# Tail of the weighted-mean kernel: two by-row tail blocks in one buffer, ring-only lane sums reduced straight to SBUF, half-width by-row matmuls, scratch GpSimd op removed

A Trainium2 kernel in raw Bass, reviewed for correctness before it was run.

## The reference

~~~python
import numpy as np
import jax
import jax.numpy as jnp
def _softmax(x, axis=-1):
    return jax.nn.softmax(x, axis=axis)
def _gelu(x):
    return jax.nn.gelu(x, approximate=True)
def _silu(x):
    return jax.nn.silu(x)
def _sigmoid(x):
    return jax.nn.sigmoid(x)
def _layernorm(x, axis=-1, eps=1e-05):
    m = jnp.mean(x, axis=axis, keepdims=True)
    v = jnp.var(x, axis=axis, keepdims=True)
    return (x - m) / jnp.sqrt(v + eps)
def _scatter_add(tgt, idx, src, axis=0):
    return tgt.at[idx].add(src)
def _segment_sum(src, seg, n):
    return jax.ops.segment_sum(src, seg, n)
kernel_name = 'mk_rec_standalone_d1_rec_r8_7617a6'
def setup_inputs(seed: int=0):
    np.random.seed(seed)
    _w = jnp.asarray
    def _rec_inputs():
        import jax
        import jax.numpy as jnp
        _rk = jax.random.key(seed)
        r_inputs = jax.random.uniform(jax.random.fold_in(_rk, 1), (512, 12500), jnp.float32, 0.0, 1)
        return r_inputs
    r_inputs = _rec_inputs()
    def _L0_rec_setup():
        import jax, jax.numpy as jnp
        import numpy as np
        BATCH = 256
        BUCKETS = 12500
        DIM = 64
        key = jax.random.key(seed)
        k1, k2 = jax.random.split(key)
        inputs = jax.random.uniform(k1, (BATCH, BUCKETS), dtype=jnp.float32)
        embeddings = jax.random.normal(k2, (BUCKETS, DIM), dtype=jnp.float32)
        return {'inputs': inputs, 'embeddings': embeddings}
    _L0_rec_all = _L0_rec_setup()
    _L0_rec_in = {k: v for k, v in _L0_rec_all.items() if k in ('embeddings',)}
    del _L0_rec_all
    return {'r_inputs': r_inputs, 'L0_rec_embeddings': _L0_rec_in['embeddings']}
def reference(r_inputs, L0_rec_embeddings):
    import jax
    import jax.numpy as jnp
    def _L0_rec_ref(inputs, embeddings):
        import jax, jax.numpy as jnp
        import numpy as np
        BATCH = 256
        BUCKETS = 12500
        DIM = 64
        out = jnp.matmul(inputs, embeddings)
        s = jnp.sum(inputs, axis=-1, keepdims=True)
        out = jnp.where(s > 0, out / s, jnp.zeros_like(out))
        return out
    y = _L0_rec_ref(r_inputs, L0_rec_embeddings)
    return y
_drawn_inputs = setup_inputs
def setup_inputs(seed=0):
    import zlib
    import numpy as np
    out = dict(_drawn_inputs(seed))
    spreads = {}
    factors = {}
    for name, (base, spread) in spreads.items():
        noise = np.random.default_rng([zlib.crc32(name.encode()), seed]).standard_normal(out[name].shape)
        drawn = base * np.exp(spread * noise) if base else spread * noise
        out[name] = jnp.asarray(drawn.astype(out[name].dtype))
    for name, factor in factors.items():
        out[name] = (out[name] * factor).astype(out[name].dtype)
    return out
~~~

## The kernel before

This version passed the check below.

~~~python
from contextlib import ExitStack
import concourse.bass as bass
from concourse import mybir
ALU = mybir.AluOpType
AX = mybir.AxisListType
F32 = mybir.dt.float32
U32 = mybir.dt.uint32
P = 128
ROWS = 512
BUCKETS = 12500
DIM = 64
WIDTH = ROWS + DIM
TILES = P // DIM
TILE_ROWS = ROWS // TILES
GROUPS = ROWS // P
TILE_GROUPS = GROUPS // TILES
CHUNKS = 4
SLOTS = 4
BLOCK = CHUNKS * P
BLOCKS = BUCKETS // BLOCK
HEAD = BUCKETS - BLOCKS * BLOCK
HEAD_CHUNKS = [HEAD - P, P]
LAST = BLOCKS - 1
SPLIT = LAST - 1
ROUNDS = LAST // SLOTS
WIDE = ROUNDS * SLOTS + 1
assert LAST == ROUNDS * SLOTS + 3 and 0 < HEAD_CHUNKS[0] <= P and GROUPS == TILES * TILE_GROUPS
def weighted_mean_kernel(nc, packed, out):
    def block_source(first_bucket):
        return packed[bass.ds(first_bucket, BLOCK), :].rearrange("(p c) f -> p c f", c=CHUNKS)
    with ExitStack() as ctx:
        def sb(name, shape, dt=F32):
            return ctx.enter_context(nc.sbuf_tensor(name, shape, dt))
        def psum(name, shape):
            return ctx.enter_context(nc.psum_tensor(name, shape, F32))
        def sem(name):
            return ctx.enter_context(nc.semaphore(name))
        ring = sb("ring", [P, SLOTS, CHUNKS, WIDTH])
        head = sb("head", [P, len(HEAD_CHUNKS), WIDTH])
        last = sb("last", [P, CHUNKS, WIDTH + 1])
        identity = sb("identity", [P, DIM])
        turned_in = sb("turned_in", [P, TILE_ROWS])
        lane_sum = sb("lane_sum", [P, ROWS])
        inverse = sb("inverse", [P, GROUPS])
        positive = sb("positive", [P, GROUPS], U32)
        quotient = sb("quotient", [P, GROUPS, DIM])
        result = sb("result", [P, GROUPS, DIM])
        lane_acc = psum("lane_acc", [P, CHUNKS, ROWS])
        lane_fold = psum("lane_fold", [P, ROWS])
        products = psum("products", [P, ROWS])
        by_row = psum("by_row", [P, TILES, ROWS])
        groups = by_row[:, :, 0:TILE_GROUPS * (DIM + 1)].rearrange("p t (h w) -> p t h w", w=DIM + 1)
        row_sum = groups[:, :, :, DIM]
        head_loaded = [sem(f"head_loaded{i}") for i in range(len(HEAD_CHUNKS))]
        slot_loaded = [sem(f"slot_loaded{s}") for s in range(SLOTS)]
        split_loaded = [sem(f"split_loaded{c}") for c in range(CHUNKS)]
        last_loaded = [sem(f"last_loaded{c}") for c in range(CHUNKS)]
        slot_used = [sem(f"slot_used{s}") for s in range(SLOTS)]
        sums_cleared = sem("sums_cleared")
        head_added = sem("head_added")
        block_added = sem("block_added")
        folded = sem("folded")
        identity_step = sem("identity_step")
        ones_set = sem("ones_set")
        scr_sem = sem("scr_sem"); scr = sb("scr", [P, 512])
        result_cleared = sem("result_cleared")
        products_done = sem("products_done")
        products_copied = sem("products_copied")
        rows_done = sem("rows_done")
        finish_step = sem("finish_step")
        out_stored = sem("out_stored")
        block = ctx.enter_context(nc.Block())
        @block.sync
        def _(sp):
            at = 0
            for i, n in enumerate(HEAD_CHUNKS):
                sp.dma_start(head[0:n, i, :], packed[at:at + n, :]).then_inc(head_loaded[i], 16)
                at += n
            for s in range(SLOTS):
                sp.dma_start(ring[:, s], block_source(HEAD + s * BLOCK)).then_inc(slot_loaded[s], 16)
            with sp.Fori(1, ROUNDS) as r:
                for s in range(SLOTS):
                    sp.wait_ge(slot_used[s], r * 2)
                    sp.dma_start(ring[:, s], block_source((r * SLOTS + s) * BLOCK + HEAD)).then_inc(slot_loaded[s], 16)
            for b in range(ROUNDS * SLOTS, LAST):
                s = b % SLOTS
                sp.wait_ge(slot_used[s], ROUNDS * 2)
                if b < SPLIT:
                    sp.dma_start(ring[:, s], block_source(HEAD + b * BLOCK)).then_inc(slot_loaded[s], 16)
                else:
                    for c in range(CHUNKS):
                        sp.dma_start(ring[:, s, c], block_source(HEAD + b * BLOCK)[:, c]).then_inc(split_loaded[c], 16)
            for c in range(CHUNKS):
                sp.dma_start(last[:, c, 0:WIDTH], block_source(HEAD + LAST * BLOCK)[:, c]).then_inc(last_loaded[c], 16)
            sp.wait_ge(finish_step, 4)
            sp.dma_start(out[:, :, :], result[:, :, :]).then_inc(out_stored, 16)
            sp.wait_ge(out_stored, 16)
        @block.tensor
        def _(pe):
            def multiply(chunk, start=False, stop=False):
                for t in range(TILES):
                    mm = nc.tensor.matmul(products[DIM * t:DIM * (t + 1), 0:TILE_ROWS], chunk[:, ROWS:WIDTH],
                                          chunk[:, TILE_ROWS * t:TILE_ROWS * (t + 1)], start=start, stop=stop)
                return mm
            def add_by_row(held, streamed, first_column, stop=False):
                for g in range(GROUPS):
                    mm = nc.tensor.matmul(groups[:, g // TILE_GROUPS, g % TILE_GROUPS, first_column:],
                                          held[:, P * g:P * (g + 1)], streamed, start=False, stop=stop,
                                          skip_group_check=True)
                return mm
            for i, n in enumerate(HEAD_CHUNKS):
                pe.wait_ge(head_loaded[i], 16)
                multiply(head[0:n, i, :], start=(i == 0))
            with pe.Fori(0, ROUNDS) as r:
                for s in range(SLOTS):
                    pe.wait_ge(slot_loaded[s], (r + 1) * 16)
                    for c in range(CHUNKS):
                        mm = multiply(ring[:, s, c, :])
                    mm.then_inc(slot_used[s], 1)
            for b in range(ROUNDS * SLOTS, LAST):
                s = b % SLOTS
                if b < SPLIT:
                    pe.wait_ge(slot_loaded[s], (ROUNDS + 1) * 16)
                for c in range(CHUNKS):
                    if b == SPLIT:
                        pe.wait_ge(split_loaded[c], 16)
                    mm = multiply(ring[:, s, c, :], stop=(b == SPLIT and c == CHUNKS - 1))
            mm.then_inc(products_done, 1)
            pe.wait_ge(identity_step, 1 + TILES)
            pe.wait_ge(products_copied, 1)
            for g in range(GROUPS):
                t, h = g // TILE_GROUPS, g % TILE_GROUPS
                lanes = slice(DIM * t, DIM * (t + 1))
                nc.tensor.matmul(groups[:, t, h, 0:DIM], turned_in[lanes, P * h:P * (h + 1)], identity[lanes, :],
                                 is_transpose=True, start=(h == 0), stop=False, skip_group_check=True)
            pe.wait_ge(ones_set, 1)
            for c in range(CHUNKS):
                if c == CHUNKS - 1:
                    pe.wait_ge(folded, 1 + 2 * CHUNKS)
                    add_by_row(lane_sum, last[:, 0, WIDTH:], DIM)
                pe.wait_ge(last_loaded[c], 16)
                mm = add_by_row(last[:, c, :], last[:, c, ROWS:], 0, stop=(c == CHUNKS - 1))
            mm.then_inc(rows_done, 1)
        @block.vector
        def _(dve):
            def add_block(s, adds):
                nc.vector.tensor_tensor(lane_acc[:, :, :], ring[:, s, :, 0:ROWS], lane_acc[:, :, :],
                                        ALU.add).then_inc(block_added, 1)
                dve.wait_ge(block_added, adds)
                dve.sem_inc(slot_used[s], 1)
            nc.vector.memset(lane_acc[:, :, :], 0.0).then_inc(sums_cleared, 1)
            dve.wait_ge(sums_cleared, 1)
            for i, n in enumerate(HEAD_CHUNKS):
                dve.wait_ge(head_loaded[i], 16)
                nc.vector.tensor_tensor(lane_acc[0:n, i, :], head[0:n, i, 0:ROWS], lane_acc[0:n, i, :],
                                        ALU.add).then_inc(head_added, 1)
            dve.wait_ge(head_added, len(HEAD_CHUNKS))
            with dve.Fori(0, ROUNDS) as r:
                for s in range(SLOTS):
                    dve.wait_ge(slot_loaded[s], (r + 1) * 16)
                    add_block(s, r * SLOTS + s + 1)
            for b in range(ROUNDS * SLOTS, WIDE):
                dve.wait_ge(slot_loaded[b % SLOTS], (ROUNDS + 1) * 16)
                add_block(b % SLOTS, b + 1)
            nc.vector.tensor_reduce(lane_fold[:, :], lane_acc[:, :, :].rearrange("p c r -> p r c"), AX.X,
                                    ALU.add).then_inc(folded, 1)
            folds = 1
            for b in range(WIDE, LAST):
                for c in range(CHUNKS):
                    if b == SPLIT:
                        dve.wait_ge(split_loaded[c], 16)
                    elif c == 0:
                        dve.wait_ge(slot_loaded[b % SLOTS], (ROUNDS + 1) * 16)
                    dve.wait_ge(folded, folds)
                    to = lane_sum if b == SPLIT and c == CHUNKS - 1 else lane_fold
                    nc.vector.tensor_tensor(to[:, :], ring[:, b % SLOTS, c, 0:ROWS], lane_fold[:, :],
                                            ALU.add).then_inc(folded, 1)
                    folds += 1
            dve.wait_ge(rows_done, 1)
            inverse_by_tile = inverse[:, :].rearrange("p (t h) -> p t h", t=TILES)
            positive_by_tile = positive[:, :].rearrange("p (t h) -> p t h", t=TILES)
            quotient_by_tile = quotient[:, :, :].rearrange("p (t h) d -> p t h d", t=TILES)
            nc.vector.reciprocal(inverse_by_tile, row_sum).then_inc(finish_step, 1)
            nc.vector.tensor_scalar(positive_by_tile, row_sum, 0.0, None, ALU.is_gt).then_inc(finish_step, 1)
            dve.wait_ge(finish_step, 1)
            nc.vector.tensor_tensor(quotient_by_tile, groups[:, :, :, 0:DIM],
                                    inverse_by_tile.unsqueeze(3).broadcast_to([P, TILES, TILE_GROUPS, DIM]), ALU.mult).then_inc(finish_step, 1)
            dve.wait_ge(finish_step, 3)
            dve.wait_ge(result_cleared, 1)
            nc.vector.copy_predicated(result[:, :, :], positive[:, :].unsqueeze(2).broadcast_to([P, GROUPS, DIM]),
                                      quotient[:, :, :]).then_inc(finish_step, 1)
        @block.scalar
        def _(act):
            act.wait_ge(products_done, 1)
            nc.scalar.copy(turned_in[:, :], products[:, 0:TILE_ROWS]).then_inc(products_copied, 1)
        @block.gpsimd
        def _(pool):
            nc.gpsimd.memset(identity[:, :], 0.0).then_inc(identity_step, 1)
            nc.gpsimd.memset(last[:, :, WIDTH:], 1.0).then_inc(ones_set, 1)
            nc.gpsimd.memset(result[:, :, :], 0.0).then_inc(result_cleared, 1)
            pool.wait_ge(head_loaded[1], 16)
            nc.gpsimd.tensor_tensor(scr[:, 0:512], head[:, 1, 0:ROWS], head[:, 1, 0:ROWS], ALU.add).then_inc(scr_sem, 1)
            for t in range(TILES):
                pool.wait_ge(identity_step, 1 + t)
                nc.gpsimd.affine_select(out=identity[:, :], in_=identity[:, :], compare_op=ALU.not_equal, fill=1.0,
                                        base=-DIM * t, pattern=[[-1, DIM]],
                                        channel_multiplier=1).then_inc(identity_step, 1)
def kernel(r_inputs, L0_rec_embeddings):
    import numpy as np
    import concourse.bacc as bacc
    from concourse.bass_utils import run_bass_kernel_spmd
    packed = np.concatenate([np.asarray(r_inputs).T, np.asarray(L0_rec_embeddings)], axis=1)
    nc = bacc.Bacc("TRN2", target_bir_lowering=False, num_devices=1)
    packed_dram = nc.dram_tensor("packed_dram", packed.shape, F32, kind="ExternalInput").ap()
    out_dram = nc.dram_tensor("out_dram", (P, GROUPS, DIM), F32, kind="ExternalOutput").ap()
    weighted_mean_kernel(nc, packed_dram, out_dram)
    ran = run_bass_kernel_spmd(nc, [{"packed_dram": packed}], core_ids=[0])
    return np.ascontiguousarray(ran.results[0]["out_dram"].transpose(1, 0, 2)).reshape(ROWS, DIM)
~~~

## The change

The last two 512-bucket blocks now go into a dedicated `tail` buffer and are multiplied by row with a ones column, so the tensor engine produces their row sums too. The vector engine sums only the head and the 22 ring blocks in `lane_acc`, then folds the four chunks into `lane_sum` with one `tensor_reduce`, which drops the serial chain of chunk folds and the `lane_fold` bank. By-row matmuls are cut into two 64-row halves, the output shape that `multiply` already uses. A leftover scratch operation on GpSimd goes away.

~~~diff
--- before.py
+++ after.py
@@ -19,13 +19,14 @@
 BLOCK = CHUNKS * P
 BLOCKS = BUCKETS // BLOCK
 HEAD = BUCKETS - BLOCKS * BLOCK
 HEAD_CHUNKS = [HEAD - P, P]
-LAST = BLOCKS - 1
-SPLIT = LAST - 1
-ROUNDS = LAST // SLOTS
-WIDE = ROUNDS * SLOTS + 1
-assert LAST == ROUNDS * SLOTS + 3 and 0 < HEAD_CHUNKS[0] <= P and GROUPS == TILES * TILE_GROUPS
+TAIL_BLOCKS = 2
+RING_BLOCKS = BLOCKS - TAIL_BLOCKS
+SPLIT = RING_BLOCKS - 1
+ROUNDS = RING_BLOCKS // SLOTS
+TAIL = TAIL_BLOCKS * CHUNKS
+assert 0 < HEAD_CHUNKS[0] <= P and GROUPS == TILES * TILE_GROUPS and RING_BLOCKS > ROUNDS * SLOTS
 def weighted_mean_kernel(nc, packed, out):
     def block_source(first_bucket):
         return packed[bass.ds(first_bucket, BLOCK), :].rearrange("(p c) f -> p c f", c=CHUNKS)
     with ExitStack() as ctx:
@@ -36,34 +37,32 @@
         def sem(name):
             return ctx.enter_context(nc.semaphore(name))
         ring = sb("ring", [P, SLOTS, CHUNKS, WIDTH])
         head = sb("head", [P, len(HEAD_CHUNKS), WIDTH])
-        last = sb("last", [P, CHUNKS, WIDTH + 1])
+        tail = sb("tail", [P, TAIL, WIDTH + 1])
         identity = sb("identity", [P, DIM])
         turned_in = sb("turned_in", [P, TILE_ROWS])
         lane_sum = sb("lane_sum", [P, ROWS])
         inverse = sb("inverse", [P, GROUPS])
         positive = sb("positive", [P, GROUPS], U32)
         quotient = sb("quotient", [P, GROUPS, DIM])
         result = sb("result", [P, GROUPS, DIM])
         lane_acc = psum("lane_acc", [P, CHUNKS, ROWS])
-        lane_fold = psum("lane_fold", [P, ROWS])
         products = psum("products", [P, ROWS])
         by_row = psum("by_row", [P, TILES, ROWS])
         groups = by_row[:, :, 0:TILE_GROUPS * (DIM + 1)].rearrange("p t (h w) -> p t h w", w=DIM + 1)
         row_sum = groups[:, :, :, DIM]
         head_loaded = [sem(f"head_loaded{i}") for i in range(len(HEAD_CHUNKS))]
         slot_loaded = [sem(f"slot_loaded{s}") for s in range(SLOTS)]
         split_loaded = [sem(f"split_loaded{c}") for c in range(CHUNKS)]
-        last_loaded = [sem(f"last_loaded{c}") for c in range(CHUNKS)]
+        tail_loaded = [sem(f"tail_loaded{c}") for c in range(TAIL)]
         slot_used = [sem(f"slot_used{s}") for s in range(SLOTS)]
         sums_cleared = sem("sums_cleared")
         head_added = sem("head_added")
         block_added = sem("block_added")
-        folded = sem("folded")
+        lanes_summed = sem("lanes_summed")
         identity_step = sem("identity_step")
         ones_set = sem("ones_set")
-        scr_sem = sem("scr_sem"); scr = sb("scr", [P, 512])
         result_cleared = sem("result_cleared")
         products_done = sem("products_done")
         products_copied = sem("products_copied")
         rows_done = sem("rows_done")
@@ -81,18 +80,19 @@
             with sp.Fori(1, ROUNDS) as r:
                 for s in range(SLOTS):
                     sp.wait_ge(slot_used[s], r * 2)
                     sp.dma_start(ring[:, s], block_source((r * SLOTS + s) * BLOCK + HEAD)).then_inc(slot_loaded[s], 16)
-            for b in range(ROUNDS * SLOTS, LAST):
+            for b in range(ROUNDS * SLOTS, RING_BLOCKS):
                 s = b % SLOTS
                 sp.wait_ge(slot_used[s], ROUNDS * 2)
                 if b < SPLIT:
                     sp.dma_start(ring[:, s], block_source(HEAD + b * BLOCK)).then_inc(slot_loaded[s], 16)
                 else:
                     for c in range(CHUNKS):
                         sp.dma_start(ring[:, s, c], block_source(HEAD + b * BLOCK)[:, c]).then_inc(split_loaded[c], 16)
-            for c in range(CHUNKS):
-                sp.dma_start(last[:, c, 0:WIDTH], block_source(HEAD + LAST * BLOCK)[:, c]).then_inc(last_loaded[c], 16)
+            for c in range(TAIL):
+                src = block_source(HEAD + (RING_BLOCKS + c // CHUNKS) * BLOCK)[:, c % CHUNKS]
+                sp.dma_start(tail[:, c, 0:WIDTH], src).then_inc(tail_loaded[c], 16)
             sp.wait_ge(finish_step, 4)
             sp.dma_start(out[:, :, :], result[:, :, :]).then_inc(out_stored, 16)
             sp.wait_ge(out_stored, 16)
         @block.tensor
@@ -103,11 +103,13 @@
                                           chunk[:, TILE_ROWS * t:TILE_ROWS * (t + 1)], start=start, stop=stop)
                 return mm
             def add_by_row(held, streamed, first_column, stop=False):
                 for g in range(GROUPS):
-                    mm = nc.tensor.matmul(groups[:, g // TILE_GROUPS, g % TILE_GROUPS, first_column:],
-                                          held[:, P * g:P * (g + 1)], streamed, start=False, stop=stop,
-                                          skip_group_check=True)
+                    for t in range(TILES):
+                        rows = P * g + DIM * t
+                        mm = nc.tensor.matmul(
+                            groups[DIM * t:DIM * (t + 1), g // TILE_GROUPS, g % TILE_GROUPS, first_column:],
+                            held[:, rows:rows + DIM], streamed, start=False, stop=stop, skip_group_check=True)
                 return mm
             for i, n in enumerate(HEAD_CHUNKS):
                 pe.wait_ge(head_loaded[i], 16)
                 multiply(head[0:n, i, :], start=(i == 0))
@@ -116,9 +118,9 @@
                     pe.wait_ge(slot_loaded[s], (r + 1) * 16)
                     for c in range(CHUNKS):
                         mm = multiply(ring[:, s, c, :])
                     mm.then_inc(slot_used[s], 1)
-            for b in range(ROUNDS * SLOTS, LAST):
+            for b in range(ROUNDS * SLOTS, RING_BLOCKS):
                 s = b % SLOTS
                 if b < SPLIT:
                     pe.wait_ge(slot_loaded[s], (ROUNDS + 1) * 16)
                 for c in range(CHUNKS):
@@ -133,14 +135,14 @@
                 lanes = slice(DIM * t, DIM * (t + 1))
                 nc.tensor.matmul(groups[:, t, h, 0:DIM], turned_in[lanes, P * h:P * (h + 1)], identity[lanes, :],
                                  is_transpose=True, start=(h == 0), stop=False, skip_group_check=True)
             pe.wait_ge(ones_set, 1)
-            for c in range(CHUNKS):
-                if c == CHUNKS - 1:
-                    pe.wait_ge(folded, 1 + 2 * CHUNKS)
-                    add_by_row(lane_sum, last[:, 0, WIDTH:], DIM)
-                pe.wait_ge(last_loaded[c], 16)
-                mm = add_by_row(last[:, c, :], last[:, c, ROWS:], 0, stop=(c == CHUNKS - 1))
+            for c in range(TAIL):
+                if c == TAIL - 1:
+                    pe.wait_ge(lanes_summed, 1)
+                    add_by_row(lane_sum, tail[:, 0, WIDTH:], DIM)
+                pe.wait_ge(tail_loaded[c], 16)
+                mm = add_by_row(tail[:, c, :], tail[:, c, ROWS:], 0, stop=(c == TAIL - 1))
             mm.then_inc(rows_done, 1)
         @block.vector
         def _(dve):
             def add_block(s, adds):
@@ -158,25 +160,17 @@
             with dve.Fori(0, ROUNDS) as r:
                 for s in range(SLOTS):
                     dve.wait_ge(slot_loaded[s], (r + 1) * 16)
                     add_block(s, r * SLOTS + s + 1)
-            for b in range(ROUNDS * SLOTS, WIDE):
-                dve.wait_ge(slot_loaded[b % SLOTS], (ROUNDS + 1) * 16)
+            for b in range(ROUNDS * SLOTS, RING_BLOCKS):
+                if b < SPLIT:
+                    dve.wait_ge(slot_loaded[b % SLOTS], (ROUNDS + 1) * 16)
+                else:
+                    for c in range(CHUNKS):
+                        dve.wait_ge(split_loaded[c], 16)
                 add_block(b % SLOTS, b + 1)
-            nc.vector.tensor_reduce(lane_fold[:, :], lane_acc[:, :, :].rearrange("p c r -> p r c"), AX.X,
-                                    ALU.add).then_inc(folded, 1)
-            folds = 1
-            for b in range(WIDE, LAST):
-                for c in range(CHUNKS):
-                    if b == SPLIT:
-                        dve.wait_ge(split_loaded[c], 16)
-                    elif c == 0:
-                        dve.wait_ge(slot_loaded[b % SLOTS], (ROUNDS + 1) * 16)
-                    dve.wait_ge(folded, folds)
-                    to = lane_sum if b == SPLIT and c == CHUNKS - 1 else lane_fold
-                    nc.vector.tensor_tensor(to[:, :], ring[:, b % SLOTS, c, 0:ROWS], lane_fold[:, :],
-                                            ALU.add).then_inc(folded, 1)
-                    folds += 1
+            nc.vector.tensor_reduce(lane_sum[:, :], lane_acc[:, :, :].rearrange("p c r -> p r c"), AX.X,
+                                    ALU.add).then_inc(lanes_summed, 1)
             dve.wait_ge(rows_done, 1)
             inverse_by_tile = inverse[:, :].rearrange("p (t h) -> p t h", t=TILES)
             positive_by_tile = positive[:, :].rearrange("p (t h) -> p t h", t=TILES)
             quotient_by_tile = quotient[:, :, :].rearrange("p (t h) d -> p t h d", t=TILES)
@@ -195,12 +189,10 @@
             nc.scalar.copy(turned_in[:, :], products[:, 0:TILE_ROWS]).then_inc(products_copied, 1)
         @block.gpsimd
         def _(pool):
             nc.gpsimd.memset(identity[:, :], 0.0).then_inc(identity_step, 1)
-            nc.gpsimd.memset(last[:, :, WIDTH:], 1.0).then_inc(ones_set, 1)
+            nc.gpsimd.memset(tail[:, :, WIDTH:], 1.0).then_inc(ones_set, 1)
             nc.gpsimd.memset(result[:, :, :], 0.0).then_inc(result_cleared, 1)
-            pool.wait_ge(head_loaded[1], 16)
-            nc.gpsimd.tensor_tensor(scr[:, 0:512], head[:, 1, 0:ROWS], head[:, 1, 0:ROWS], ALU.add).then_inc(scr_sem, 1)
             for t in range(TILES):
                 pool.wait_ge(identity_step, 1 + t)
                 nc.gpsimd.affine_select(out=identity[:, :], in_=identity[:, :], compare_op=ALU.not_equal, fill=1.0,
                                         base=-DIM * t, pattern=[[-1, DIM]],
~~~

## The check

The check is the build for the chip, then a run in the instruction-level simulator with its race detector on. The run must end, and the outputs must be finite and agree with the reference within bounds. The ways it can end:

A. it passes
B. a data race: two accesses to the same memory (SBUF, PSUM or DRAM) that nothing orders, a PSUM bank conflict among them
C. a semaphore race: a wait that different increments can meet, or an increment or clear that is not ordered with a wait and can change what the wait sees
D. deadlock or hang: instructions wait on each other for ever, whether the build finds the cycle, the simulator stops, or the run times out
E. NaN or inf turns up in an output or on the way
F. wrong values: finite, but they differ from the reference by more than the check allows
G. a read of memory that was never written or still holds another tile's data, or an access out of bounds
H. the build refuses the kernel: no space, an operand or instruction that the hardware rules do not allow, or a check of the builder such as low-precision accumulation
I. the chip stops the program with an error

## The review, before the run

**Constants.** `BLOCKS` = 24, `HEAD` = 212 and `HEAD_CHUNKS` = [84, 128]. `RING_BLOCKS` = 22, `SPLIT` = 21, `ROUNDS` = 5 and `TAIL` = 8. The ring covers buckets 212 to 11475. The tail starts at 212 + 22·512 = 11476 and ends at 12500. Every bucket is counted once. No use of `LAST`, `WIDE`, `lane_fold`, `folded`, `last` or `scr` remains.

**Ring slots.**
- `slot_loaded[0]` gets one initial load, four in the `Fori` and one for b = 20. That is 96, which matches `(ROUNDS + 1) * 16` on both readers.
- Block 21 uses slot 1 through `split_loaded[c]`. PE waits per chunk, and DVE waits for all four before `add_block(1, 22)`.
- SP waits `slot_used[s] >= ROUNDS * 2` = 10 before reloading slots 0 and 1. Five PE and five DVE increments give exactly 10.
- The new eleventh increment on `slot_used[1]` comes from DVE after block 21 has landed, so it follows SP's wait. It cannot stand in for a missing PE increment.

**`lane_acc` and `lane_sum`.** `add_block` waits `block_added >= b + 1`, so the last add is complete at 22 before `tensor_reduce` reads. The reduce takes one PSUM input and writes all 128×512 fp32 of `lane_sum` in SBUF. PE reads that only after `pe.wait_ge(lanes_summed, 1)`. DVE does not depend on the tail phase until `rows_done`, so there is no cycle.

**Tail buffer.** Each of the eight DMAs has its own semaphore and is waited on at 16. No tail bytes are reused. The GpSimd memset writes column 576 only, disjoint from `tail[:, c, 0:WIDTH]`, and `ones_set` orders it before PE's reads. `tail[:, c, ROWS:]` has 65 columns and `groups[..., 0:]` has 65 columns. The row-sum addition is 1 column against 1.

**By-row matmuls: the place that deserves the least trust.**
- With `rows = P * g + DIM * t`, output partition 64t+i of group g holds row 128g+64t+i. This agrees with the final transpose to (group, partition).
- An output at partition 0 or 64 with K = 128 and M = 64 is the same column placement as `multiply`, which passed.
- The transposes with `start=(h == 0)` write all 128 partitions, so they clear the written-bits of the whole bank in all four quadrants. The Trainium skill's PSUM page states that this clearing is per bank and 32-partition quadrant.
- The h = 1 transpose has no start and overwrites, because its columns' bits are clear.
- In the tail, columns 0–63 are set and accumulate. Column 64 is clear, so the first tail chunk overwrites it separately in each half. A 64-row write covers whole quadrants, so neither half disturbs the other's bits.
- The `lane_sum` addition comes at c = 7, after column 64 was written by c = 0..6, so it accumulates.
- `rows_done` rides on the last matmul, g = 3 and t = 1. The skill's TensorE page says matmuls complete in program order. `products_done` already relies on the same thing with two column tiles.

**PSUM banks.** `lane_acc` takes 4, `products` 1 and `by_row` 2, so 7 of 8. The DVE reduce may overlap PE work, but in different banks. ACT reads `products` after `products_done`, and PE resumes only after `products_copied`. DVE reads `by_row` after `rows_done`.

**GpSimd.** Nothing consumed `scr` or its semaphore. The `identity_step` chain is still memset 1, then two selects to 3, and PE waits for 3.

**Build limits.** SBUF use is about 65 KiB per partition, with `tail` at 18464 bytes. There are 34 named semaphores. `multiply` gets `stop` at b = 21, c = 3, inside the loop `range(20, 22)`. By-row matmuls keep `skip_group_check=True`.

**Numerics.** All data is fp32 and only the summation order changes. Row sums of uniform values are near 6250, so the reciprocal and the predicate are safe.

The remaining doubt is a rule on mixing the row-tiled transposes with column-tiled accumulation in one bank. Their array regions overlap, and PE issues them in order.

Chances: A 91%, B 3%, C 1%, D 1%, E 0.5%, F 1.5%, G 0.5%, H 1%, I 0.5%.

Forecast: A

## The result

The version passed the check.

## Why

The printed result is one pass. No run with a part left out is shown, so what follows rests on tracing the code, and the slips named are not run.

**Written-bits in `by_row`.** This is the riskiest place. The transposes put the products of the head and the ring into columns 0–63 of each group. Those with `start=(h == 0)` write all 128 partitions, so they clear the bits in all four quadrants of their bank. Each tail matmul then uses `start=False`. Columns 0–63 accumulate onto the transposed products. Column 64 is still clear, so its first write in each half overwrites. A half is 64 rows, exactly two quadrants, so the two halves never share a bit.

With `start=True` on the first tail chunk, each matmul would have cleared its half of the bank again and overwritten the transposed products. The result would be finite but wrong.

**Row mapping.** `rows = P * g + DIM * t` and the output slice `DIM * t:DIM * (t + 1)` move together, so partition 64t+i of group g still holds row 128g+64t+i. Without `DIM * t` on the output side, both halves would have landed on partitions 0–63.

**Which waits block 21 uses.** `slot_loaded[1]` receives one initial load and four from the `Fori`, so it ends at 80. Block 21 signals `split_loaded[c]` instead. The new branch `dve.wait_ge(split_loaded[c], 16)` is therefore necessary. Waiting for `(ROUNDS + 1) * 16` = 96 there would never have ended.

**Row sums counted once.** DVE adds the head and ring blocks 0 to 21 into `lane_acc`. The tail's sums come only from the ones column in `add_by_row(tail[:, c, :], tail[:, c, ROWS:], 0, ...)`. Had DVE also added a tail block, the divisor would have been about 1/24 too large.

**`lane_sum`.** `add_block` waits for `block_added`, which reaches 22 before the `tensor_reduce`. PE holds at `pe.wait_ge(lanes_summed, 1)`. Without that wait, PE's reads of `lane_sum` would race with the reduce. The reduce waits for nothing on PE's tail path, so no cycle forms.

**Slot reuse.** SP waits for `ROUNDS * 2` = 10 on `slot_used[1]`, made of five PE and five DVE increments. The eleventh follows the load of block 21, which SP issues only after that wait.

**Removed scratch work.** Nothing waited on `scr_sem` or read `scr`, and the `identity_step` chain is unchanged at 3.

The evidence does not settle whether the change is faster, because no timing is shown.

## On a chip

The 64-row tail matmuls follow the half-height transposes into the same PSUM banks with no completion wait between them, and no run on a chip is shown. The Trainium skill's PSUM page says different column tiles may use one bank at once, on disjoint partitions, but different row tiles may not; in the code the row tile `t` of each transpose also selects its bank, so the transposes' two row tiles never share one, but no run on silicon is shown for the switch to full-height, column-tiled matmuls in those banks.

## The review in hindsight

The forecast was right. The deciding step was tracing the written-bits through the transposes and then through each half: "A 64-row write covers whole quadrants, so neither half disturbs the other's bits." Together with the counts on `slot_loaded`, `split_loaded` and `slot_used`, that closed the likeliest faults.

Three small flaws remain. The closing doubt about row-tiled transposes was left vague, though the code narrows it: `groups[:, t, h, 0:DIM]` with `turned_in[lanes, ...]` gives each row tile its own bank. The SBUF figure "about 65 KiB" is really 65344 bytes, or about 63.8 KiB, which changes nothing. The review also counted the loads on `slot_loaded[0]` but not those on `slot_loaded[1]`; that count of 80 shows why the new `split_loaded` branch on DVE is needed.

## What to carry to other kernels

When an accumulating matmul is split into smaller outputs, check that each piece covers whole 32-partition quadrants, and follow which write clears and which sets the bits of every column. When work moves between engines or buffers, recount the increments on each semaphore per slot, since the last block of a ring may signal a different semaphore from the others. Check too that each input block reaches every total exactly once, because a block counted twice gives finite, wrong numbers.
